# A change to a kernel

A Trainium2 kernel in raw Bass. Each change is traced through the code before it is run; then its result is given, and at the end why.

## The inputs

The reference program's inputs, by name, type and shape:

~~~text
L0_attn_a_x: float32 [2, 2048, 128]
L0_attn_a_Wq: float32 [128, 128]
L0_attn_a_bq: float32 [128]
L0_attn_a_Wk: float32 [128, 128]
L0_attn_a_bk: float32 [128]
L0_attn_a_Wv: float32 [128, 128]
L0_attn_a_bv: float32 [128]
L0_attn_a_Wo: float32 [128, 128]
L0_attn_a_bo: float32 [128]
L0_attn_b_W_up: float32 [128, 128]
L0_attn_b_W_v: float32 [128, 128]
L0_attn_b_W_proj: float32 [128, 128]
L0_attn_b_identity: float32 [128]
L0_attn_b_W_scan_raw: float32 [128, 128]
L0_ffn_Wg: float32 [128, 16]
L0_ffn_w1: float32 [16, 128, 512]
L0_ffn_w2: float32 [16, 512, 128]
~~~

## The kernel

This version passes the check below. Parts that the changes do not touch are left out, as marked.

~~~python
import concourse.bass as bass
from concourse import mybir
from contextlib import ExitStack
fp32 = mybir.dt.float32
bf16 = mybir.dt.bfloat16
i32 = mybir.dt.int32
ALU = mybir.AluOpType
ACT = mybir.ActivationFunctionType
AX = mybir.AxisListType
P = 128
B, T, D = 2, 2048, 128
N = B * T
H = 16
HD = D // H
# ... lines 15 to 17 left out
LEAST = -3e38
NEWTON = (15 / 8, -10 / 8, 3 / 8)
class Steps:
    def __init__(self, engine, semaphore, base=0):
        self.engine, self.semaphore, self.base, self.n = engine, semaphore, base, 0
    def then(self, instruction):
        self.n += 1
        instruction.then_inc(self.semaphore, 1)
        self.engine.wait_ge(self.semaphore, self.base + self.n)
# ... lines 27 to 44 left out
def project(nc, c, x, Wq, bq, Wk, bk, Wv, bv, Wo, bo, Wscan, q_parts, k_parts):
# ... lines 46 to 49 left out
    with ExitStack() as cx:
        def sb(name, shape, dt=fp32):
            return cx.enter_context(nc.sbuf_tensor(name, shape, dt))
        def ps(name, shape=(P, CH)):
            return cx.enter_context(nc.psum_tensor(name, list(shape), fp32))
        sem = stage_semaphores(nc, cx, "project_")
# ... lines 56 to 68 left out
        squares = sb("squares", [P, D])
# ... lines 70 to 73 left out
        psV = [ps(f"psV{u}") for u in range(2)]
        x_loaded = [sem(f"x_loaded{b}") for b in range(B)]
        w_loaded, b_loaded, made = sem("w_loaded"), sem("b_loaded"), sem("made")
# ... lines 77 to 79 left out
        xT_in_psum, xT_copied, v_in_psum, v_done, full_done = (
            sem(n) for n in ("xT_in_psum", "xT_copied", "v_in_psum", "v_done", "full_done"))
# ... lines 82 to 88 left out
        def _(sp):
# ... lines 90 to 97 left out
            sp.dma_start(bv_rows[:], bv.rearrange("(a d) -> a d", a=1).broadcast_to([P, D])).then_inc(b_loaded, 16)
            sp.dma_start(c.bo_rows[:], bo.rearrange("(a d) -> a d", a=1).broadcast_to([P, D])).then_inc(b_loaded, 16)
# ... lines 100 to 109 left out
        def _(pool):
            for t, value in ((c.ident, 0.0), (c.ident_b, 0.0), (c.mask_b, 0.0), (c.mask, 0.0), (c.select, 0.0),
                             (ones, 1.0)):
                nc.gpsimd.memset(t[:], value).then_inc(made, 1)
            pool.wait_ge(made, 6)
            for m in (c.ident, c.ident_b):
                nc.gpsimd.affine_select(out=m[:], in_=m[:], compare_op=ALU.not_equal, fill=1.0, base=0,
                                        pattern=[[-1, P]], channel_multiplier=1).then_inc(made, 1)
            nc.gpsimd.affine_select(out=c.mask_b[:], in_=c.mask_b[:], compare_op=ALU.is_ge, fill=MASKED, base=0,
                                    pattern=[[-1, P]], channel_multiplier=1).then_inc(made, 1)
            nc.gpsimd.affine_select(out=c.mask[:, 3 * P:], in_=c.mask[:, 3 * P:], compare_op=ALU.is_ge,
                                    fill=MASKED, base=0, pattern=[[-1, P]], channel_multiplier=1).then_inc(made, 1)
            for g in range(4):
                pool.wait_ge(made, 10 + g)
                nc.gpsimd.affine_select(out=c.select[:], in_=c.select[:], compare_op=ALU.not_equal, fill=1.0,
                                        base=-32 * g, pattern=[[-1, HD + 1]], channel_multiplier=1).then_inc(made, 1)
            def normalise(ch, u):
# ... lines 127 to 132 left out
                nc.gpsimd.tensor_tensor(xn[u][:], centred[u][:], rstd[sl].unsqueeze(2).broadcast_to([P, TC, D]),
                                        ALU.mult).then_inc(xn_ready, 1)
# ... lines 135 to 145 left out
        def _(dve):
# ... lines 147 to 164 left out
            with dve.Fori(0, NCH // 4) as it:
                for k in range(4):
# ... lines 167 to 178 left out
                    dve.wait_ge(v_in_psum, ch + 3)
                    nc.vector.tensor_tensor(c.V[:, :, bass.ds(ch, 1), :, :].rearrange("p h c i d -> p (c i) h d"),
                                            psV[u][:].rearrange("p (i h d) -> p i h d", i=TC, h=H),
                                            bv_rows[:].rearrange("p (h d) -> p h d", h=H).unsqueeze(1)
                                            .broadcast_to([P, TC, H, HD]), ALU.add).then_inc(v_done, 1)
# ... lines 184 to 186 left out
            nc.vector.tensor_scalar(c.S[:, 0, :], c.S_nat[:], norm[:, 2:3], None, ALU.mult).then_inc(norm_dve, 1)
            dve.wait_ge(norm_pe, 2)
            nc.vector.tensor_copy(c.S[:, 1, :], psT[0][:, 0:D]).then_inc(norm_dve, 1)
            dve.wait_ge(norm_dve, 3)
        @block.scalar
        def _(act):
# ... lines 193 to 196 left out
            nc.scalar.activation(squares[:], c.S_nat[:], ACT.Square, accum_out=norm[:, 0:1]).then_inc(norm_act, 1)
# ... lines 198 to 204 left out
            with act.Fori(0, NCH // 4) as it:
                for k in range(4):
                    ch, u = it * 4 + k, k % 2
                    act.wait_ge(xT_in_psum, ch + 3)
                    act.wait_ge(v_in_psum, ch + 1)
# ... lines 210 to 219 left out
        def _(pe):
            pe.sem_inc(xT_in_psum, 2)
            pe.sem_inc(v_in_psum, 2)
# ... lines 223 to 225 left out
            pe.wait_ge(made, 8)
# ... lines 227 to 234 left out
            with pe.Fori(0, NCH // 4) as it:
                for k in range(4):
# ... lines 237 to 251 left out
                    last.then_inc(v_in_psum, 1)
            pe.wait_ge(norm_dve, 2)
            pe.wait_ge(xT_copied, NCH + 2)
            nc.tensor.transpose(psT[0][:, 0:D], c.S[:, 0, :], c.ident[:]).then_inc(norm_pe, 1)
def constants(nc, cx, c):
    def sb(name, shape, dt=fp32):
        return cx.enter_context(nc.sbuf_tensor(name, shape, dt))
    c.ident = sb("ident", [P, P])
    c.ident_b = sb("ident_b", [P, P], bf16)
    c.X = sb("X", [P, NT, D])
    c.S = sb("S_pair", [P, 2, D])
def attention_tensors(nc, cx, c):
    def sb(name, shape, dt=fp32):
        return cx.enter_context(nc.sbuf_tensor(name, shape, dt))
# ... lines 266 to 273 left out
def attend(nc, c, q_parts, k_parts, max_dram):
    NH = B * H
    NQ = T // P
    G = 4
# ... lines 278 to 280 left out
    ROWS = P
    MROW = P - 2
    STEPS = [(g, kt) for g in range(G) for kt in range(4 * g + 4)]
    NS = len(STEPS)
# ... lines 285 to 293 left out
    with ExitStack() as cx:
        def sb(name, shape, dt=fp32):
            return cx.enter_context(nc.sbuf_tensor(name, shape, dt))
        def ps(name, shape=(P, 512), dt=fp32):
            return cx.enter_context(nc.psum_tensor(name, list(shape), dt))
        sem = stage_semaphores(nc, cx, "attend_")
# ... lines 300 to 327 left out
        ones_loaded, made, zeroed, v_staged = sem("ones_loaded"), sem("made"), sem("zeroed"), sem("v_staged")
# ... lines 329 to 347 left out
        def wait(engine, semaphore, value):
            if not isinstance(value, int) or value > 0:
                engine.wait_ge(semaphore, value)
# ... lines 351 to 358 left out
        def _(sp):
            def load(s, j, r):
                rows, cols = bass.ds(s % H * HD, HD), bass.ds(s // H * T, T)
# ... lines 362 to 387 left out
            sp.wait_ge(made, FILLED)
# ... lines 389 to 400 left out
        def _(pool):
            n = 0
            for t, value in [(t, 0.0) for t in Vp] + [(t, LEAST) for t in chunk_max] + [(probs0, 0.0), (ones_row, 1.0)]:
                nc.gpsimd.memset(t[:], value).then_inc(made, 1)
                n += 1
            pool.wait_ge(made, n)
            for t in Vp:
                nc.gpsimd.memset(t[:, :, HD:HD + 1], 1.0).then_inc(made, 1)
            nc.gpsimd.memset(b_tile[:], NEWTON[1])
            nc.gpsimd.tensor_scalar(a_ident[:], c.ident[:], NEWTON[0], None, ALU.mult).then_inc(made, 1)
            pool.wait_ge(made, n + R + 1)
            assert (n, n + R + 1) == (FILLED, MADE)
            nc.gpsimd.tensor_tensor(c.X[:], c.X[:], c.bo_rows[:].unsqueeze(1).broadcast_to([P, NT, D]), ALU.add)
            def section(s, j, r, exp, nxt):
                if nxt:
                    h, b = (s + 1) % H, (s + 1) // H
                    wait(pool, pv_done, (s - 1) * NBATCH + 1)
                    nc.gpsimd.tensor_copy(Vp[(r + 1) % R][:, :, 0:HD], c.V[:, bass.ds(h, 1), bass.ds(b * 4, 4), :, :]
                                          .rearrange("p h c i d -> p (h c i) d")).then_inc(v_staged, 1)
                if exp:
                    pool.wait_ge(misc_read, reads(s, "A") + 1)
                    nc.gpsimd.tensor_tensor(A_b[:], A[:], b_tile[:], ALU.mult).then_inc(newton_pool, 1)
                    pool.wait_ge(newton_pool, s * 2 + 1)
                    nc.gpsimd.tensor_tensor(Z[:], A_b[:], a_ident[:], ALU.add).then_inc(newton_pool, 1)
            sections(pool, section)
        @block.vector
        def _(dve):
# ... lines 428 to 430 left out
            dve.wait_ge(made, MADE)
            def negate_maxima(s, r, f):
                half = neg_max_b[r][:, f]
                nc.vector.tensor_reduce(neg_max[r][:, f, :], chunk_max[r][:, f * NQ // 2:(f + 1) * NQ // 2, :],
                                        axis=AX.X, op=ALU.max, negate=True).then_inc(neg_max_steps, 1)
# ... lines 436 to 440 left out
            def normalise(s):
                dve.wait_ge(combined, s * G)
# ... lines 443 to 447 left out
            def newton(s):
                dve.wait_ge(newton_mm, s * 3 + 2)
                dve.wait_ge(newton_pool, s * 2 + 2)
                nc.vector.scalar_tensor_tensor(out=Y[:], in0=newton_ps[:, 0:D], scalar=NEWTON[2], in1=Z[:],
                                               op0=ALU.mult, op1=ALU.add).then_inc(misc_read, 1)
            def section(s, j, r, exp, nxt):
                first = isinstance(s, int) and s <= 0
                r1 = (r + 1) % R
                for k, (i, ck) in enumerate(MAXES if nxt else []):
                    dve.wait_ge(max_scored, (s + 1) * NS + (k + 1))
                    scores, out = ps_max[(k + r1) % R], chunk_max[r1][:, i, ck:ck + 1]
                    if ck < i // 4:
                        nc.vector.tensor_reduce(out, scores[:], axis=AX.X, op=ALU.max).then_inc(max_reduced, 1)
                    else:
                        w = (i % 4 + 1) * P
                        dve.sem_inc(diagonals, 1)
                        nc.vector.tensor_tensor_reduce(out=scores[:, 0:w], in0=scores[:, 0:w], in1=c.mask[:, 4 * P - w:],
                                                       scale=1.0, scalar=LEAST, op0=ALU.add, op1=ALU.max,
# ... lines 466 to 483 left out
        def _(act):
            act.wait_ge(made, FILLED)
            def copy_rows(s, j, r, f):
                act.wait_ge(rows_in_psum, s * 2 + (f + 1))
                wait(act, max_rows_stored[f], s * 16)
                nc.scalar.activation(max_rows[f][:], rows_ps, ACT.Copy).then_inc(misc_read, 1)
            def copy_group(s, g):
                batches = s * NBATCH + (GROUP_END[g] + 1)
                act.wait_ge(pv_done, batches)
                wait(act, combined, s * G + (g - 1))
                nc.scalar.activation(O_sb[g % 2][:], ps_o[:], ACT.Copy).then_inc(o_copied, 1)
            def section(s, j, r, exp, nxt):
# ... lines 496 to 499 left out
                for n in range(NBATCH):
                    wait(act, pv_done, s * NBATCH + (1 - NBATCH if n == 0 else n - 3 if n <= 3 else n - 2))
                    for q in range(4):
# ... lines 503 to 507 left out
                        nc.scalar.activation(dst, ps_s[(k + r) % R][:, q0:], ACT.Exp, scale=SCALE).then_inc(exp_done, 1)
# ... lines 509 to 527 left out
        def _(pe):
            pe.wait_ge(made, MADE)
            def score(s, j, r, k):
# ... lines 531 to 538 left out
                wait(pe, exp_done, s * NS + (k - 2))
# ... lines 540 to 546 left out
            def score_for_max(s, j, r, k):
# ... lines 548 to 551 left out
                wait(pe, max_reduced, s * NS + (k - 2))
                nc.tensor.matmul(ps_max[(k + r) % R][:, 0:w], Q[r][0:MROW, i * P:(i + 1) * P],
                                 K[r][0:MROW, ck * QW:ck * QW + w], start=True, stop=True).then_inc(max_scored, 1)
            def products(s, r, n):
# ... lines 556 to 559 left out
                if STEPS[4 * n][1] == 0:
                    wait(pe, o_copied, s * G + g)
# ... lines 562 to 568 left out
            def combine(s, g):
                pe.wait_ge(o_copied, s * G + (g + 1))
# ... lines 571 to 578 left out
            def between(s, j, r, n, exp, nxt):
                first = isinstance(s, int) and s == 0
                j1, r1 = following(j, r)
                def misc(name):
                    wait(pe, misc_read, reads(s, name, nxt))
# ... lines 584 to 611 left out
                if n == 6:
                    nc.tensor.matmul(newton_ps[:, 0:D], c.S[:, 1, :], Y[:], start=True, stop=True)
                    nc.tensor.matmul(newton_ps[:, D:], Y[:], c.S[:, 1, :], start=True, stop=True).then_inc(newton_mm, 1)
# ... lines 615 to 630 left out
def project_out(nc, c):
    TC = 4
    NCH = NT // TC
    with ExitStack() as cx:
        sem = stage_semaphores(nc, cx, "project_out_")
# ... lines 636 to 670 left out
        def _(dve):
            for ch in range(NCH):
                dve.wait_ge(y_in_psum, ch + 1)
                x = c.X[:, ch * TC:(ch + 1) * TC, :].rearrange("p i d -> p (i d)")
                nc.vector.tensor_tensor(x, psY[ch % 2][:], x, ALU.add).then_inc(y_done, 1)
            dve.wait_ge(y_done, NCH)
E_ = 16
F = 512
CAP = (N + E_ - 1) // E_
ROW = D + 2
def moe(nc, c, name, Wg, w1, w2, dispatched, routed):
    J = NT
# ... lines 683 to 688 left out
    with ExitStack() as cx:
        def sb(n, shape, dt=fp32):
            return cx.enter_context(nc.sbuf_tensor(f"{name}_{n}", shape, dt))
        def ps(n, shape):
            return cx.enter_context(nc.psum_tensor(f"{name}_{n}", shape, fp32))
        sem = stage_semaphores(nc, cx, f"{name}_")
        X = c.X
# ... lines 696 to 701 left out
        rows = sb("rows", [P, J, ROW])
        best = sb("best", [P, J])
        work = sb("work", [P, J, E_])
        expd = sb("expd", [P, J, E_])
# ... lines 706 to 710 left out
        earlier = [sb(f"earlier{h}", [P, E_, (h + 1) * JH]) for h in range(2)]
# ... lines 712 to 730 left out
        wg_loaded, made, blanked, blank_made = (sem(n) for n in ("wg_loaded", "made", "blanked", "blank_made"))
# ... lines 732 to 760 left out
        def _(pool):
            nc.gpsimd.memset(blank[:], 0.0).then_inc(blank_made, 1)
            for t in restart:
                nc.gpsimd.memset(t[:], 1.0).then_inc(made, 1)
            nc.gpsimd.memset(up_to[:], 1.0).then_inc(made, 1)
            nc.gpsimd.memset(ones[:], 1.0).then_inc(made, 1)
            nc.gpsimd.memset(onehot[:, 0, :], 0.0).then_inc(made, 1)
            nc.gpsimd.iota(weight[:], pattern=[[0, J], [-1, E_]], base=E_, channel_multiplier=0,
                           allow_small_or_imprecise_dtypes=True).then_inc(made, 1)
            nc.gpsimd.iota(token[:], pattern=[[P, J]], base=0, channel_multiplier=1,
                           allow_small_or_imprecise_dtypes=True).then_inc(made, 1)
            pool.wait_ge(blank_made, 1)
            pool.wait_ge(made, 7)
            nc.gpsimd.iota(blank[:, :, D:D + 1], pattern=[[1, J]], base=N, channel_multiplier=J,
                           allow_small_or_imprecise_dtypes=True).then_inc(blank_made, 1)
            for t in restart:
                nc.gpsimd.memset(t[:, :, 0:1], 0.0).then_inc(made, 1)
            nc.gpsimd.affine_select(out=up_to[:], in_=up_to[:], compare_op=ALU.is_ge, fill=0.0, base=0,
                                    pattern=[[1, P]], channel_multiplier=-1).then_inc(made, 1)
            pool.wait_ge(blanked, 32)
            for half in range(2):
                pool.wait_ge(rows_copied, (half + 1) * NCH // 2)
                pool.wait_ge(slots_ready, 3 * (half + 1))
                for j in range(half * JH, (half + 1) * JH):
                    pool.indirect_dma_start(dispatched, bass.IndirectOffsetOnAxis(ap=slot_i[:, j:j + 1], axis=0),
                                            rows[:, j, :], None).then_inc(scattered, 16)
# ... lines 787 to 795 left out
        def _(dve):
            steps = Steps(dve, steps_done)
            for j in range(J):
                nc.vector.bn_stats(st[:, j:j + 1, :], X[:, j:j + 1, :]).then_inc(stats, 1)
# ... lines 800 to 803 left out
            def normalise(half):
                for ch in range(half * NCH // 2, (half + 1) * NCH // 2):
# ... lines 806 to 808 left out
                    for i in range(TC):
                        j = ch * TC + i
                        nc.vector.tensor_scalar(xs[ch % 4][:, i, :], X[:, j, :], mean[:, j:j + 1], rstd[:, j:j + 1],
                                                ALU.subtract, ALU.mult).then_inc(xs_ready, 1)
            def route(half):
# ... lines 814 to 819 left out
                nc.vector.tensor_tensor(expd[:, tiles], logits[half], best_b, ALU.subtract).then_inc(slots_ready, 1)
# ... lines 821 to 833 left out
                loc1, valid, first_slot, slot, trash, diff, dest, total = (small[:, k, tiles] for k in range(8))
                steps.then(nc.vector.tensor_reduce(loc1, place[:, tiles], axis=AX.X, op=ALU.add))
                nc.vector.tensor_scalar(valid, loc1, float(CAP), None, ALU.is_le)
                nc.vector.tensor_scalar(trash, token[:, tiles], float(N), None, ALU.add)
                steps.then(nc.vector.tensor_scalar(first_slot, rank[:, tiles], -float(CAP), float(E_ * CAP - 1), ALU.mult,
                                                   ALU.add))
                steps.then(nc.vector.tensor_tensor(slot, first_slot, loc1, ALU.add))
                steps.then(nc.vector.tensor_tensor(diff, slot, trash, ALU.subtract))
                steps.then(nc.vector.tensor_tensor(slot, diff, valid, ALU.mult))
                steps.then(nc.vector.tensor_tensor(dest, slot, trash, ALU.add))
                nc.vector.tensor_copy(slot_i[:, tiles], dest).then_inc(slots_ready, 1)
                nc.vector.tensor_copy(rows[:, tiles, D], token[:, tiles])
                dve.wait_ge(exp_done, half + 1)
                steps.then(nc.vector.tensor_reduce(total, work[:, tiles], axis=AX.X, op=ALU.add))
                nc.vector.reciprocal(rows[:, tiles, D + 1], total).then_inc(slots_ready, 1)
                assert steps.n == 5 + (half + 1) * HALF_STEPS
            dve.wait_ge(made, 10)
# ... lines 851 to 854 left out
            for e in range(E_):
# ... lines 856 to 864 left out
                for s in range(S2):
                    nc.vector.tensor_scalar(y[u][:, s, :], psY[u][:, s * D:(s + 1) * D],
                                            d_sb[:, e * S2 + s, D + 1:D + 2], None, ALU.mult).then_inc(y_done, 1)
        @block.scalar
        def _(act):
            act.wait_ge(steps_done, 4)
            nc.scalar.activation(std[:], var[:], ACT.Sqrt).then_inc(std_done, 1)
            def copy_tokens(ch):
# ... lines 873 to 876 left out
                nc.scalar.activation(rows[:, ch * TC:(ch + 1) * TC, 0:D], xs[ch % 4][:], ACT.Copy)\
                  .then_inc(rows_copied, 1)
            def copy_totals(half):
                tiles = slice(half * JH, (half + 1) * JH)
# ... lines 881 to 886 left out
                nc.scalar.activation(work[:, tiles], expd[:, tiles], ACT.Exp).then_inc(exp_done, 1)
# ... lines 888 to 909 left out
        def _(pe):
# ... lines 911 to 925 left out
            def count(half):
                mine = slice(half * JH * E_, (half + 1) * JH * E_)
# ... lines 928 to 932 left out
            pe.wait_ge(made, 10)
# ... lines 934 to 979 left out
LANES = 4
W_LANE = D // LANES
SC = 4
CW = N // SC // P
SHIFTS = [1 << k for k in range(T.bit_length() - 1)]
PAD = SHIFTS[-1]
RMS_EPS = 1e-8
def scan_tensors(nc, cx, c):
    def sb(name, shape, dt=fp32):
        return cx.enter_context(nc.sbuf_tensor(name, shape, dt))
    c.X2 = c.X[:].rearrange("p (c j) d -> p c j d", c=SC)
    c.q = sb("q", [P, SC, CW, D])
    c.v2 = sb("v2", [P, SC, CW, D])
    c.Wproj_T = sb("Wproj_T", [P, D])
    c.L = [sb(f"L{ch}", [P, CW, D]) for ch in range(SC)]
    c.U = [sb(f"U{u}", [P, CW, D]) for u in range(2)]
    c.UT = [sb(f"UT{u}", [P, CW * P]) for u in range(2)]
def token_rows(t, ch):
    return t.rearrange("(c j p) d -> p c j d", c=SC, j=CW)[:, bass.ds(ch, 1), :, :].rearrange("p c j d -> p (c j) d")
def padded_rows(t, ch, shift=0):
    first = ch // (SC // B) * (PAD + T) + PAD + ch % (SC // B) * (CW * P) - shift
    return t[first:first + CW * P, :].rearrange("(j p) d -> p j d", j=CW)
def scan_inputs(nc, c, routed, W_up, W_v, W_proj, identity, scanned):
    with ExitStack() as cx:
        def sb(name, shape, dt=fp32):
            return cx.enter_context(nc.sbuf_tensor(name, shape, dt))
        def ps(name):
            return cx.enter_context(nc.psum_tensor(name, [P, CW * P], fp32))
        sem = stage_semaphores(nc, cx, "scan_inputs_")
# ... lines 1009 to 1015 left out
        psQ, psV = ps("psQ_b"), ps("psV_b")
# ... lines 1017 to 1022 left out
        xn_ready, xT_in_psum, xT_copied, q_in_psum, v_in_psum, q_copied, v_copied = (
            sem(n) for n in ("xn_ready", "xT_in_psum", "xT_copied", "q_in_psum", "v_in_psum", "q_copied", "v_copied"))
        block = cx.enter_context(nc.Block())
        @block.sync
        def _(sp):
            for ch in range(SC):
                sp.dma_start(c.L[ch][:], token_rows(routed, ch)).then_inc(loaded[ch], 16)
            for m, w in enumerate((W_up, W_v, W_proj)):
                sp.dma_start(W_nat[:, m, :], w).then_inc(w_loaded, 16)
            sp.dma_start(ident_row[:], identity.rearrange("(a d) -> a d", a=1).broadcast_to([P, D]))\
              .then_inc(identity_loaded, 16)
            sp.wait_ge(identity_loaded, 16)
            for t in scanned:
                for b in range(B):
                    pads = t[b * (PAD + T):b * (PAD + T) + PAD, :].rearrange("(p j) d -> p j d", j=PAD // P)
                    sp.dma_start(pads, ident_row[:].unsqueeze(1).broadcast_to([P, PAD // P, D])).then_inc(padded, 16)
# ... lines 1039 to 1044 left out
        def _(pool):
            for ch in range(SC):
                pool.wait_ge(loaded[ch], 16)
                nc.gpsimd.tensor_tensor(c.X2[:, ch], c.X2[:, ch], c.L[ch][:], ALU.add).then_inc(summed, 1)
        @block.vector
        def _(dve):
# ... lines 1051 to 1053 left out
            tiles = c.X
            for ch in range(SC):
                dve.wait_ge(summed, ch + 1)
                for j in range(CW):
                    i = ch * CW + j
# ... lines 1059 to 1064 left out
            def normalise(ch):
                if ch >= 2:
                    dve.wait_ge(xT_in_psum, ch - 1)
                for j in range(CW):
                    i = ch * CW + j
                    last = nc.vector.tensor_scalar(c.U[ch % 2][:, j, :], c.X2[:, ch, j, :], mean[:, i:i + 1],
                                                   rstd[:, i:i + 1], ALU.subtract, ALU.mult)
# ... lines 1072 to 1074 left out
            for ch in range(SC):
                if ch + 2 < SC:
                    normalise(ch + 2)
                dve.wait_ge(v_in_psum, ch + 1)
                nc.vector.tensor_copy(c.v2[:, ch].rearrange("p j d -> p (j d)"), psV[:]).then_inc(v_copied, 1)
            dve.wait_ge(v_copied, SC)
        @block.scalar
        def _(act):
            act.wait_ge(stat_steps, 4)
            nc.scalar.activation(std[:], var[:], ACT.Sqrt).then_inc(std_done, 1)
            def copy_tokens(ch):
                act.wait_ge(xT_in_psum, ch + 1)
                if ch >= 2:
                    act.wait_ge(v_in_psum, ch - 1)
                nc.scalar.activation(c.UT[ch % 2][:], psT[ch % 2][:], ACT.Copy).then_inc(xT_copied, 1)
# ... lines 1090 to 1096 left out
        def _(pe):
# ... lines 1098 to 1102 left out
            def turn(ch):
# ... lines 1104 to 1106 left out
                for j in range(CW):
                    last = nc.tensor.transpose(psT[ch % 2][:, j * P:(j + 1) * P], c.U[ch % 2][:, j, :], c.ident[:])
                last.then_inc(xT_in_psum, 1)
            turn(0)
            for ch in range(SC):
                if ch + 1 < SC:
                    turn(ch + 1)
                pe.wait_ge(xT_copied, ch + 1)
                for m, (dst, read, ready) in enumerate(((psQ, q_copied, q_in_psum), (psV, v_copied, v_in_psum))):
                    if ch >= 1:
                        pe.wait_ge(read, ch)
                    for j in range(CW):
                        last = nc.tensor.matmul(dst[:, j * D:(j + 1) * D], c.UT[ch % 2][:, j * P:(j + 1) * P],
                                                W_T[:, m, :], start=True, stop=True)
                    last.then_inc(ready, 1)
def scan(nc, c, scanned):
    LA, LW, CE = LANES, W_LANE, CW * D
    NS = len(SHIFTS)
    G = NS * SC
    ROWS = CW * LA
    HC = CW // 2
    LAG = 3
    with ExitStack() as cx:
        def sb(name, shape, dt=fp32):
            return cx.enter_context(nc.sbuf_tensor(name, shape, dt))
        def ps(name, width):
            return cx.enter_context(nc.psum_tensor(name, [P, width], fp32))
# ... lines 1134 to 1140 stand in the diff
        best = sb("best_score", [P, LA * CW])
# ... lines 1142 to 1157 stand in the diff
        u_in_psum, uT_copied, v_in_psum = (sem(n) for n in ("u_in_psum", "uT_copied", "v_in_psum"))
        zT_in_psum, zT_copied, z_in_psum, z_done = (
            sem(n) for n in ("zT_in_psum", "zT_copied", "z_in_psum", "z_done"))
        squared, total_sq_done, ss_done, eps_done, ms_done, rs_log, rs_done = (
            sem(n) for n in ("squared", "total_sq_done", "ss_done", "eps_done", "ms_done", "rs_log", "rs_done"))
        block = cx.enter_context(nc.Block())
        def chunks(engine, section):
            for ch in range(SC):
                section(ch, 0, ch, True)
            with engine.Fori(1, NS) as s:
                for ch in range(SC):
                    section(s * SC + ch, s, ch, True)
            for k in range(LAG):
                section(G + k, NS, k, False)
        def wait(engine, semaphore, value):
            if not isinstance(value, int) or value > 0:
                engine.wait_ge(semaphore, value)
        def reached(g, lag):
            return not isinstance(g, int) or 0 <= g - lag < G
        @block.sync
        def _(sp):
            for ch in range(SC):
                sp.dma_start(c.L[ch][:], padded_rows(scanned[0], ch, SHIFTS[0])).then_inc(l_loaded[ch], 16)
            for s in range(NS - 1):
                for ch in range(SC):
                    sp.wait_ge(x_new, s * SC + ch + 1)
                    sp.dma_start(padded_rows(scanned[(s + 1) % 2], ch), c.q[:, ch]).then_inc(x_stored[ch], 16)
# ... lines 1185 to 1229 stand in the diff
                    dve.wait_ge(best_done, g)
                    nc.vector.tensor_tensor(shifted[:], scores, best[:].unsqueeze(2).broadcast_to([P, LA * CW, LA]),
                                            ALU.subtract).then_inc(shifted_done, 1)
                    dve.wait_ge(exp_done, g)
# ... lines 1234 to 1260 stand in the diff
            def section(g, s, ch, head):
                u, v = ch % 2, 1 - ch % 2
                def copy_z(half):
                    cols = slice(half * CE // 2, (half + 1) * CE // 2)
                    act.wait_ge(zT_in_psum, (g - 2) * 2 + (half + 1))
                    nc.scalar.activation(zT[:, cols], psZT[:, cols], ACT.Copy).then_inc(zT_copied, 1)
                def copy_u(half):
                    cols = slice(half * CE // 2, (half + 1) * CE // 2)
                    act.wait_ge(u_in_psum, g * 2 + (half + 1))
                    nc.scalar.activation(c.UT[u][:, cols], psU[:], ACT.Copy).then_inc(uT_copied, 1)
                if reached(g, 1):
# ... lines 1272 to 1284 stand in the diff
                    for half in range(2):
                        act.wait_ge(z_in_psum, (g - 2) * 2 + (half + 1))
                        last = nc.scalar.activation(squares[:, half * ROWS // 2:(half + 1) * ROWS // 2]
                                                    .rearrange("p r d -> p (r d)"),
                                                    psZ[:, half * CE // 2:(half + 1) * CE // 2], ACT.Square)
                    last.then_inc(squared, 1)
                if head:
                    copy_u(1)
                if reached(g, 2):
                    act.wait_ge(ms_done, g - 1)
                    nc.scalar.activation(log_ms[:], lane_ms[:], ACT.Ln).then_inc(rs_log, 1)
                    act.wait_ge(rs_log, g - 1)
                    wait(act, z_done, g - 2)
                    nc.scalar.activation(rs[:], log_ms[:], ACT.Exp, scale=-0.5).then_inc(rs_done, 1)
            chunks(act, section)
        @block.tensor
        def _(pe):
# ... lines 1302 to 1309 stand in the diff
                                                is_transpose=True)
                    last.then_inc(sT_in_psum, 1)
                def turn_scores():
                    pe.wait_ge(sT_copied, g)
                    wait(pe, shifted_done, g - 1)
                    nc.tensor.transpose(psS[:, P:2 * P], scores_T[:], c.ident[:]).then_inc(s_in_psum, 1)
                def sum_z(tiles):
                    for j in tiles:
                        for m in range(LA):
                            last = nc.tensor.matmul(psZT[:, j * P:(j + 1) * P], weighted[u][:, j * LA + m, :, :].rearrange("p l d -> p (l d)"), c.ident[:],
                                                    start=m == 0, stop=m == LA - 1, is_transpose=True)
                    if tiles[-1] in (HC - 1, CW - 1):
                        last.then_inc(zT_in_psum, 1)
                def turn_z(half):
                    pe.wait_ge(zT_copied, (g - 2) * 2 + (half + 1))
                    for j in range(half * HC, (half + 1) * HC):
                        last = nc.tensor.transpose(psZ[:, j * D:(j + 1) * D], zT[:, j * P:(j + 1) * P], c.ident[:])
                    last.then_inc(z_in_psum, 1)
                def sum_u(half):
                    wait(pe, uT_copied, g * 2 + half)
                    for j in range(half * HC, (half + 1) * HC):
                        for k, t in enumerate((c.L[ch][:, j, :], c.q[:, ch, j, :])):
                            last = nc.tensor.matmul(psU[:, j % HC * P:(j % HC + 1) * P], t, c.ident[:], start=k == 0,
                                                    stop=k == 1, is_transpose=True)
                    last.then_inc(u_in_psum, 1)
# ... lines 1335 to 1341 stand in the diff
                    turn_scores()
                if reached(g, 2):
                    sum_z(range(HC // 2, HC))
                if head:
                    pe.wait_ge(l_loaded[ch], s * 16 + 16)
# ... lines 1347 to 1364 stand in the diff
        def ps(name):
            return cx.enter_context(nc.psum_tensor(name, [P, CW * P], fp32))
        sem = stage_semaphores(nc, cx, "scan_outputs_")
        psT = [ps(f"psT_o{u}") for u in range(2)]
        psY = [ps(f"psY_o{u}") for u in range(2)]
        gated, gT_in_psum, gT_copied, y_in_psum, y_done = (
            sem(n) for n in ("gated", "gT_in_psum", "gT_copied", "y_in_psum", "y_done"))
        block = cx.enter_context(nc.Block())
        @block.gpsimd
        def _(pool):
            for ch in range(SC):
                if ch >= 2:
                    pool.wait_ge(gT_in_psum, ch - 1)
                nc.gpsimd.tensor_tensor(c.U[ch % 2][:], c.q[:, ch], c.v2[:, ch], ALU.mult).then_inc(gated, 1)
        @block.tensor
        def _(pe):
            for ch in range(SC):
                pe.wait_ge(gated, ch + 1)
                if ch >= 2:
                    pe.wait_ge(gT_copied, ch - 1)
                for j in range(CW):
                    last = nc.tensor.transpose(psT[ch % 2][:, j * P:(j + 1) * P], c.U[ch % 2][:, j, :], c.ident[:])
                last.then_inc(gT_in_psum, 1)
# ... lines 1388 to 1390 left out
                for j in range(CW):
                    last = nc.tensor.matmul(psY[ch % 2][:, j * D:(j + 1) * D], c.UT[ch % 2][:, j * P:(j + 1) * P],
# ... lines 1393 to 1395 left out
        def _(act):
            for ch in range(SC):
# ... lines 1398 to 1400 left out
                nc.scalar.activation(c.UT[ch % 2][:], psT[ch % 2][:], ACT.Copy).then_inc(gT_copied, 1)
        @block.vector
        def _(dve):
            for ch in range(SC):
                dve.wait_ge(y_in_psum, ch + 1)
                nc.vector.tensor_tensor(c.X2[:, ch].rearrange("p j d -> p (j d)"), psY[ch % 2][:],
                                        c.X2[:, ch].rearrange("p j d -> p (j d)"), ALU.add).then_inc(y_done, 1)
            dve.wait_ge(y_done, SC)
def final_sum(nc, c, routed, out):
    with ExitStack() as cx:
        r_sb = [cx.enter_context(nc.sbuf_tensor(f"r_last{ch}", [P, CW, D], fp32)) for ch in range(SC)]
        sem = stage_semaphores(nc, cx, "final_sum_")
# ... lines 1413 to 1424 left out
        def _(dve):
            for ch in range(SC):
                dve.wait_ge(loaded[ch], 16)
                nc.vector.tensor_tensor(r_sb[ch][:], c.X[:, ch * CW:(ch + 1) * CW, :], r_sb[ch][:], ALU.add)\
# ... lines 1429 to 1474 left out
~~~

## The check

Each version is built for the chip and then run in the instruction-level simulator with its race detector on. The run must end, and the outputs must be finite and agree with the reference within bounds. A version can fail by a data race, a semaphore race, a deadlock, NaN or inf, wrong values, a read of memory that it has not written, or a refusal by the build. The simulator fills memory that was never written with NaN and refuses most reads of bytes that still belong to an earlier tile.

## Change 1, to the kernel above

~~~diff
--- before.py
+++ after.py
@@ -1134,7 +1134,6 @@
         sem = stage_semaphores(nc, cx, "scan_")
         lane_products = [sb(f"lane_products{u}", [P, LA, ROWS, LW]) for u in range(2)]
         weighted = [sb(f"weighted{u}", [P, ROWS, LA, LW]) for u in range(2)]
-        z_normed = sb("z_normed", [P, CW, D])
         squares = sb("z_squares", [P, ROWS, LW])
         zT = sb("zT", [P, CE])
         scores_T = sb("scores_T", [P, P])
@@ -1142,16 +1141,16 @@
         shifted = sb("shifted_scores", [P, LA * CW, LA])
         expd = sb("exp_scores", [P, LA, ROWS])
         total = sb("total", [P, LA, CW])
-        total_sq = [sb(f"total_sq{u}", [P, LA, CW]) for u in range(2)]
         ss, with_eps, lane_ms, log_ms, rs = (sb(n, [P, CW, LA]) for n in ("ss", "with_eps", "lane_ms", "log_ms", "rs"))
-        lane_sq = sb("lane_sq", [P, CW, LA])
         psV, psZT, psZ = (ps(n, CE) for n in ("psV_s", "psZT", "psZ"))
         psU, psS = ps("psU", CE // 2), ps("psS", CE // 2)
         scores = psS[:, P:2 * P].rearrange("p (r m) -> p r m", m=LA)
+        total_sq = [psS[:, 2 * P + u * ROWS:2 * P + (u + 1) * ROWS].rearrange("p (l j) -> p l j", l=LA) for u in range(2)]
+        lane_sq = psS[:, 3 * P:3 * P + ROWS].rearrange("p (j l) -> p j l", l=LA)
         l_loaded = [sem(f"l_loaded{ch}") for ch in range(SC)]
         x_stored = [sem(f"x_stored{ch}") for ch in range(SC)]
         made = sem("made_s")
-        p_pool, p_dve, x_new = (sem(n) for n in ("p_pool", "p_dve", "x_new"))
+        p_done, x_new = sem("p_done"), sem("x_new")
         sT_in_psum, sT_copied, s_in_psum = (sem(n) for n in ("sT_in_psum", "sT_copied", "s_in_psum"))
         best_done, shifted_done, exp_done, total_done, weighed = (
             sem(n) for n in ("best_done", "shifted_done", "exp_done", "total_done", "weighed"))
@@ -1185,45 +1184,38 @@
                     sp.wait_ge(x_stored[ch], 16 * (s + 1))
                     sp.dma_start(c.L[ch][:], padded_rows(scanned[(s + 1) % 2], ch, SHIFTS[s + 1]))\
                       .then_inc(l_loaded[ch], 16)
-        def lane_product(engine, ch, l, out):
-            return engine.tensor_tensor(
+        def lane_product(ch, l, out):
+            return nc.gpsimd.tensor_tensor(
                 out[:, l].rearrange("p (j m) d -> p j m d", m=LA),
                 c.L[ch][:, :, l * LW:(l + 1) * LW].unsqueeze(2).broadcast_to([P, CW, LA, LW]),
                 c.q[:, ch].rearrange("p j (m d) -> p j m d", m=LA), ALU.mult)
         @block.gpsimd
         def _(pool):
-            for l in range(LA):
-                nc.gpsimd.memset(lane_sq[:, :, l], (l + 1) ** 2 / LW).then_inc(made, 1)
             def section(g, s, ch, head):
-                if reached(g, 3):
-                    pool.wait_ge(z_done, g - 2)
-                    nc.gpsimd.tensor_tensor(c.q[:, (ch - 3) % SC], c.L[(ch - 3) % SC][:], z_normed[:], ALU.add)\
-                      .then_inc(x_new, 1)
                 if head:
-                    out = lane_products[ch % 2]
                     pool.wait_ge(l_loaded[ch], s * 16 + 16)
                     wait(pool, sT_in_psum, g - 1)
-                    lane_product(nc.gpsimd, ch, 1, out)
-                    lane_product(nc.gpsimd, ch, 2, out)
-                    lane_product(nc.gpsimd, ch, 3, out).then_inc(p_pool, 1)
+                    for l in range(LA):
+                        last = lane_product(ch, l, lane_products[ch % 2])
+                    last.then_inc(p_done, 1)
             chunks(pool, section)
-            pool.wait_ge(x_new, G)
         @block.vector
         def _(dve):
+            for l in range(LA):
+                nc.vector.memset(lane_sq[:, :, l], (l + 1) ** 2 / LW).then_inc(made, 1)
             dve.wait_ge(made, LA)
             def section(g, s, ch, head):
                 u, v = ch % 2, 1 - ch % 2
                 if reached(g, 3):
                     dve.wait_ge(rs_done, g - 2)
-                    wait(dve, x_new, g - 3)
-                    nc.vector.tensor_tensor(z_normed[:].rearrange("p j (l d) -> p (j l) d", l=LA),
+                    nc.vector.tensor_tensor(psZ[:].rearrange("p (r d) -> p r d", d=LW),
                                             psZ[:].rearrange("p (r d) -> p r d", d=LW),
                                             rs[:].rearrange("p j l -> p (j l)").unsqueeze(2)
                                             .broadcast_to([P, ROWS, LW]), ALU.mult).then_inc(z_done, 1)
-                if head:
-                    dve.wait_ge(l_loaded[ch], s * 16 + 16)
-                    wait(dve, sT_in_psum, g - 1)
-                    lane_product(nc.vector, ch, 0, lane_products[u]).then_inc(p_dve, 1)
+                    dve.wait_ge(z_done, g - 2)
+                    nc.vector.tensor_tensor(c.q[:, (ch - 3) % SC].rearrange("p j d -> p (j d)"), psZ[:],
+                                            c.L[(ch - 3) % SC][:].rearrange("p j d -> p (j d)"), ALU.add)\
+                      .then_inc(x_new, 1)
                 if reached(g, 1):
                     dve.wait_ge(s_in_psum, g)
                     nc.vector.tensor_reduce(best[:], scores, axis=AX.X, op=ALU.max).then_inc(best_done, 1)
@@ -1234,27 +1226,29 @@
                     nc.vector.tensor_reduce(total[:].rearrange("p l j -> p (l j)"),
                                             expd[:].rearrange("p l (j m) -> p (l j) m", m=LA), axis=AX.X, op=ALU.add)\
                       .then_inc(total_done, 1)
-                    dve.wait_ge(v_in_psum, g)
                     wait(dve, zT_in_psum, (g - 2) * 2)
-                    nc.vector.tensor_tensor(weighted[v][:],
-                                            expd[:].rearrange("p l r -> p r l").unsqueeze(3).broadcast_to([P, ROWS, LA, LW]),
-                                            psV[:].rearrange("p (r d) -> p r d", d=LW).unsqueeze(2)
-                                            .broadcast_to([P, ROWS, LA, LW]), ALU.mult).then_inc(weighed, 1)
-                    dve.wait_ge(total_done, g)
-                    nc.vector.scalar_tensor_tensor(out=total_sq[v][:], in0=total[:], scalar=LW * RMS_EPS, in1=total[:],
-                                                   op0=ALU.mult, op1=ALU.mult).then_inc(total_sq_done, 1)
+                    for half in range(2):
+                        rows = slice(half * ROWS // 2, (half + 1) * ROWS // 2)
+                        dve.wait_ge(v_in_psum, (g - 1) * 2 + (half + 1))
+                        nc.vector.tensor_tensor(weighted[v][:, rows],
+                                                expd[:, :, rows].rearrange("p l r -> p r l").unsqueeze(3)
+                                                .broadcast_to([P, ROWS // 2, LA, LW]),
+                                                psV[:, half * CE // 2:(half + 1) * CE // 2]
+                                                .rearrange("p (r d) -> p r d", d=LW).unsqueeze(2)
+                                                .broadcast_to([P, ROWS // 2, LA, LW]), ALU.mult).then_inc(weighed, 1)
                 if reached(g, 2):
                     dve.wait_ge(squared, g - 1)
                     nc.vector.tensor_reduce(ss[:].rearrange("p j l -> p (j l)"), squares[:], axis=AX.X, op=ALU.add)\
                       .then_inc(ss_done, 1)
                     dve.wait_ge(ss_done, g - 1)
                     dve.wait_ge(total_sq_done, g - 1)
-                    nc.vector.tensor_tensor(with_eps[:], ss[:], total_sq[u][:].rearrange("p l j -> p j l"), ALU.add)\
+                    nc.vector.tensor_tensor(with_eps[:], ss[:], total_sq[u].rearrange("p l j -> p j l"), ALU.add)\
                       .then_inc(eps_done, 1)
                     dve.wait_ge(eps_done, g - 1)
                     wait(dve, rs_log, g - 2)
-                    nc.vector.tensor_tensor(lane_ms[:], with_eps[:], lane_sq[:], ALU.mult).then_inc(ms_done, 1)
+                    nc.vector.tensor_tensor(lane_ms[:], with_eps[:], lane_sq, ALU.mult).then_inc(ms_done, 1)
             chunks(dve, section)
+            dve.wait_ge(x_new, G)
         @block.scalar
         def _(act):
             act.preload_act_table_set("natural_log_exp_and_others")
@@ -1272,13 +1266,18 @@
                     act.wait_ge(sT_in_psum, g)
                     nc.scalar.activation(scores_T[:], psS[:, 0:P], ACT.Copy).then_inc(sT_copied, 1)
                     act.wait_ge(shifted_done, g)
-                    wait(act, weighed, g - 1)
+                    wait(act, weighed, g * 2 - 2)
                     nc.scalar.activation(expd[:].rearrange("p l r -> p (l r)"), shifted[:].rearrange("p r m -> p (r m)"),
                                          ACT.Exp, scale=LW ** -0.5).then_inc(exp_done, 1)
                 if reached(g, 2):
                     copy_z(0)
                 if head:
                     copy_u(0)
+                if reached(g, 1):
+                    act.wait_ge(total_done, g)
+                    wait(act, eps_done, g - 2)
+                    nc.scalar.activation(total_sq[v], total[:], ACT.Square, scale=(LW * RMS_EPS) ** 0.5)\
+                      .then_inc(total_sq_done, 1)
                 if reached(g, 2):
                     copy_z(1)
                     wait(act, ss_done, g - 2)
@@ -1302,8 +1301,7 @@
             def section(g, s, ch, head):
                 u, v = ch % 2, 1 - ch % 2
                 def sum_scores():
-                    pe.wait_ge(p_dve, g)
-                    pe.wait_ge(p_pool, g)
+                    pe.wait_ge(p_done, g)
                     products = lane_products[v][:].rearrange("p l r d -> p (l r) d")
                     for d in range(LW):
                         last = nc.tensor.matmul(psS[:, 0:P], products[:, :, d], c.ident[:], start=d == 0, stop=d == LW - 1,
@@ -1335,7 +1333,7 @@
                 if reached(g, 1):
                     sum_scores()
                 if reached(g, 2):
-                    pe.wait_ge(weighed, g - 1)
+                    pe.wait_ge(weighed, g * 2 - 2)
                     wait(pe, zT_copied, (g - 2) * 2)
                     sum_z(range(0, HC // 2))
                 if reached(g, 1):
@@ -1347,18 +1345,18 @@
                     sum_u(0)
                 if reached(g, 2):
                     sum_z(range(HC, CW))
-                    wait(pe, z_done, g - 2)
+                    wait(pe, x_new, g - 2)
                     turn_z(0)
                     turn_z(1)
                 if head:
                     sum_u(1)
-                    wait(pe, weighed, g)
-                    for j in range(CW):
-                        if j % HC == 0:
-                            pe.wait_ge(uT_copied, g * 2 + j // HC + 1)
-                        last = nc.tensor.matmul(psV[:, j * D:(j + 1) * D], c.UT[u][:, j * P:(j + 1) * P], c.S[:, 0, :],
-                                                start=True, stop=True)
-                    last.then_inc(v_in_psum, 1)
+                    for half in range(2):
+                        wait(pe, weighed, g * 2 + (half - 1))
+                        pe.wait_ge(uT_copied, g * 2 + (half + 1))
+                        for j in range(half * HC, (half + 1) * HC):
+                            last = nc.tensor.matmul(psV[:, j * D:(j + 1) * D], c.UT[u][:, j * P:(j + 1) * P],
+                                                    c.S[:, 0, :], start=True, stop=True)
+                        last.then_inc(v_in_psum, 1)
             chunks(pe, section)
 def scan_outputs(nc, c):
     with ExitStack() as cx:
~~~

### Trace

1. The diff, hunk by hunk.
 - Allocations: `z_normed`, SBUF `total_sq` and SBUF `lane_sq` go. `total_sq` and `lane_sq` become slices of `psS`. `p_pool` and `p_dve` become `p_done`.
 - Pool: does all four lane products, and loses the q update and the lane_sq memset.
 - DVE: memsets `lane_sq`, scales `psZ` in place, writes `c.q`, splits the weighting into halves, and no longer computes `total_sq`.
 - ACT: the `weighed` wait is doubled, and `total_sq` becomes a Square after `copy_u(0)`.
 - PE: `p_done`, doubled `weighed` counts, `x_new` in place of `z_done`, and psV produced in halves.

2. Sizes. CW = 4096/4/128 = 8, CE = 1024, ROWS = 32, HC = 4, G = NS*SC. `psS` is 512 fp32, exactly one 2 KiB bank. The columns are 0..127 for the transposed scores, 128..255 for `scores`, 256..319 for the two `total_sq`, and 384..415 for `lane_sq`. All are in bounds and disjoint. psV, psZT and psZ take two banks each; psU and psS take one each: eight, as before. SBUF shrinks.

3. Operand legality. Do any DVE instructions now take two PSUM inputs? The z product reads `psZ` and SBUF `rs`; the q sum reads `psZ` and `c.L`; the weighting reads `expd` and `psV`; `with_eps` reads `ss` and `total_sq`; `lane_ms` reads `with_eps` and `lane_sq`. Each has one. Everything written to PSUM is fp32. Pool touches only `c.L`, `c.q` and `lane_products`, all SBUF. Legal.

4. Pool counts. Section g ends with `p_done` = g+1. PE's `pe.wait_ge(p_done, g)` in section g covers chunk g-1. The buffer `lane_products[ch % 2]` was last read by `sum_scores` in section g-1, which brings `sT_in_psum` to g-1, and Pool waits for that. Pool's read of the new `c.q` is covered by `l_loaded`, whose load follows `x_stored`, which follows `x_new`.

5. z and q. DVE section g brings `z_done` and `x_new` to g-2. The in-place product waits `rs_done, g - 2`; the sum waits `z_done, g - 2`. PE's `turn_z` waits `x_new, g - 2`, so it overwrites psZ only after both reads. The last section, G+2, gives `x_new` = G, which `dve.wait_ge(x_new, G)` meets.

6. Weighting. DVE section g ends with `weighed` = 2g. Trip g=1: `v_in_psum` 1 then 2, which PE section 0 supplies. PE section 1 waits `weighed` 1 before half 0 and 2 before half 1. Each half of psV is one bank (512 fp32), so writer and reader stay on separate banks. `sum_z` waits 2g-2, the whole previous section. ACT's exp waits 2g-2 before overwriting `expd`. No cycle: DVE section g needs PE section g-1 and, of PE section g, `turn_scores` and `turn_z`, which come before the psV matmuls at its end, and only those need the weighting of DVE section g.

7. `total_sq` values. Square of (LW*eps)^0.5 * total equals the old product. ACT section g writes slot v after `total_done` g. The previous reader of slot v is `with_eps` in section g-1, at `eps_done` = g-2, which ACT awaits. DVE reads slot u after `total_sq_done` g-1. ACT against DVE within the bank: ACT's Square for section g precedes `squared` g-1 in ACT's FIFO, and `with_eps` waits for that; the next Square waits for `total_done` g+1, after `lane_ms`. ACT against DVE closes.

8. Now PE against DVE on the psS bank. The PSUM page of the Trainium skill says a TensorE write and a VectorE read of one bank and quadrant collide whatever the addresses, so disjoint columns do not help. Which DVE reads of psS are new? `with_eps` and `lane_ms`, at the end of each DVE section. The old ones were the max and subtract of `scores`, earlier than the weighting. PE writes psS in `sum_scores` (start of section g) and `turn_scores`.

9. `turn_scores` in section g waits `sT_copied` g, which ACT gives in section g after its section g-1 wait `act.wait_ge(ms_done, g - 1)`, there g-2, set by `lane_ms` of DVE section g-1. That one is ordered.

10. `sum_scores` in section g: its printed body is `pe.wait_ge(p_done, g)`, then LW matmuls into `psS[:, 0:P]`, then `sT_in_psum`. Is it after `lane_ms` of section g-1? Take g=4, so DVE section 3.
 - PE section 3 waits `x_new` 1 (start of DVE section 3), `weighed` 6 (end of the weighting in DVE section 3) and `uT_copied` 8 (ACT's `copy_u(1)` in section 3).
 - In ACT, `copy_u(1)` comes after `squared` 2 and before the `ms_done` wait.
 - After `squared` 2, DVE still has the `ss` reduce, `with_eps` and `lane_ms` to run.
 - `p_done` 4 comes from Pool section 3, which waits `l_loaded[3]` and `sT_in_psum` 2, neither dependent on DVE section 3.
 Nothing makes PE wait for `eps_done` or `ms_done` of DVE section 3.

11. Does timing separate them? After `squared`, DVE runs a 1024-element reduce per partition and then the two psS reads, each with a wait. PE needs one 512-column ACT copy and four matmuls before `sum_scores` begins 32 transposing matmuls. The two stretches are of like length, so overlap is plausible, and it recurs at every section from g=3 on. In the old code these operands were in SBUF, and the `weighed` wait covered every DVE read of psS.

12. The start: DVE's memset of `lane_sq` writes psS and raises `made`, whose only printed wait in this stage is DVE's. PE section 1's `sum_scores` waits only for `p_done` 1, and PE section 0 skips its `weighed` waits (values -1 and 0). So this pair is unordered too, though distant in time. The transposes' start flag clears bits, not data, so `lane_sq` keeps its values.

13. Weighing: the counts, values, operands and space hold. The open place is the psS bank, where `with_eps` and `lane_ms` of section g-1 meet `sum_scores` of section g with no wait between them. The memset pair at the start is a lesser instance. The forecast is a data race as a PSUM bank conflict; the remaining doubt is whether the detector judges by bank or by bytes.

Verdict before the run: it fails with a data race (chance of passing: 23 in 100).

### Result

The version failed with a data race.

~~~text
PsumBankConflict: PSUM bank conflict (core 0): PE WRITE(psS) and the earlier DVE WRITE(psS) both use PSUM bank 7, partitions 0-31, and nothing orders them: the earlier instruction is DVE instruction #2455 and engine PE is only synchronized with DVE instructions through #2451.
Prior Instruction I-6931 : DVE Memset out=[dt.float32@psS_set+387:[[512, 128], [4, 8]]] mode=Const constant=1056964608  update:S[scan_made_s]++1
Current Instruction I-7460 :  PE Matmult wait:S[scan_p_done]>=1 out=[dt.float32@psS_set:[[512, 128], [1, 128]]] in=[dt.float32@ident_set:[[128, 128], [1, 128]], dt.float32@lane_products0_set:[[4096, 128], [32, 128]]] start_tensor_calc=True stop_tensor_calc=False is_transpose=True tile_size=(128, 128) tile_position=(0, 0) 
~~~

## Why change 1 failed

Another version passed the same check. Against the failing version (the hunks that bear on the fault; one other is left out):

~~~diff
--- before.py
+++ after.py
@@ -1134,22 +1134,19 @@
         sem = stage_semaphores(nc, cx, "scan_")
         lane_products = [sb(f"lane_products{u}", [P, LA, ROWS, LW]) for u in range(2)]
         weighted = [sb(f"weighted{u}", [P, ROWS, LA, LW]) for u in range(2)]
-        squares = sb("z_squares", [P, ROWS, LW])
+        squares = [sb(f"z_squares{u}", [P, CW, LA, LW + 1]) for u in range(2)]
         zT = sb("zT", [P, CE])
         scores_T = sb("scores_T", [P, P])
         best = sb("best_score", [P, LA * CW])
         shifted = sb("shifted_scores", [P, LA * CW, LA])
         expd = sb("exp_scores", [P, LA, ROWS])
         total = sb("total", [P, LA, CW])
-        ss, with_eps, lane_ms, log_ms, rs = (sb(n, [P, CW, LA]) for n in ("ss", "with_eps", "lane_ms", "log_ms", "rs"))
+        mean_sq, log_ms, rs = (sb(n, [P, CW, LA]) for n in ("mean_sq", "log_ms", "rs"))
         psV, psZT, psZ = (ps(n, CE) for n in ("psV_s", "psZT", "psZ"))
         psU, psS = ps("psU", CE // 2), ps("psS", CE // 2)
         scores = psS[:, P:2 * P].rearrange("p (r m) -> p r m", m=LA)
-        total_sq = [psS[:, 2 * P + u * ROWS:2 * P + (u + 1) * ROWS].rearrange("p (l j) -> p l j", l=LA) for u in range(2)]
-        lane_sq = psS[:, 3 * P:3 * P + ROWS].rearrange("p (j l) -> p j l", l=LA)
         l_loaded = [sem(f"l_loaded{ch}") for ch in range(SC)]
         x_stored = [sem(f"x_stored{ch}") for ch in range(SC)]
-        made = sem("made_s")
         p_done, x_new = sem("p_done"), sem("x_new")
         sT_in_psum, sT_copied, s_in_psum = (sem(n) for n in ("sT_in_psum", "sT_copied", "s_in_psum"))
         best_done, shifted_done, exp_done, total_done, weighed = (
@@ -1201,9 +1197,6 @@
             chunks(pool, section)
         @block.vector
         def _(dve):
-            for l in range(LA):
-                nc.vector.memset(lane_sq[:, :, l], (l + 1) ** 2 / LW).then_inc(made, 1)
-            dve.wait_ge(made, LA)
             def section(g, s, ch, head):
                 u, v = ch % 2, 1 - ch % 2
                 if reached(g, 3):
@@ -1238,15 +1231,10 @@
                                                 .broadcast_to([P, ROWS // 2, LA, LW]), ALU.mult).then_inc(weighed, 1)
                 if reached(g, 2):
                     dve.wait_ge(squared, g - 1)
-                    nc.vector.tensor_reduce(ss[:].rearrange("p j l -> p (j l)"), squares[:], axis=AX.X, op=ALU.add)\
-                      .then_inc(ss_done, 1)
-                    dve.wait_ge(ss_done, g - 1)
-                    dve.wait_ge(total_sq_done, g - 1)
-                    nc.vector.tensor_tensor(with_eps[:], ss[:], total_sq[u].rearrange("p l j -> p j l"), ALU.add)\
-                      .then_inc(eps_done, 1)
-                    dve.wait_ge(eps_done, g - 1)
                     wait(dve, rs_log, g - 2)
-                    nc.vector.tensor_tensor(lane_ms[:], with_eps[:], lane_sq, ALU.mult).then_inc(ms_done, 1)
+                    nc.vector.tensor_reduce(mean_sq[:].rearrange("p j l -> p (j l)"),
+                                            squares[u][:].rearrange("p j l d -> p (j l) d"), axis=AX.X, op=ALU.add)\
+                      .then_inc(ms_done, 1)
             chunks(dve, section)
             dve.wait_ge(x_new, G)
         @block.scalar
@@ -1275,23 +1263,23 @@
                     copy_u(0)
                 if reached(g, 1):
                     act.wait_ge(total_done, g)
-                    wait(act, eps_done, g - 2)
-                    nc.scalar.activation(total_sq[v], total[:], ACT.Square, scale=(LW * RMS_EPS) ** 0.5)\
-                      .then_inc(total_sq_done, 1)
+                    wait(act, ms_done, g - 2)
+                    for l in range(LA):
+                        nc.scalar.activation(squares[v][:, :, l, LW], total[:, l, :], ACT.Square,
+                                             scale=(l + 1) * RMS_EPS ** 0.5)
                 if reached(g, 2):
                     copy_z(1)
-                    wait(act, ss_done, g - 2)
-                    for half in range(2):
-                        act.wait_ge(z_in_psum, (g - 2) * 2 + (half + 1))
-                        last = nc.scalar.activation(squares[:, half * ROWS // 2:(half + 1) * ROWS // 2]
-                                                    .rearrange("p r d -> p (r d)"),
-                                                    psZ[:, half * CE // 2:(half + 1) * CE // 2], ACT.Square)
+                    act.wait_ge(z_in_psum, (g - 2) * 2 + 2)
+                    for l in range(LA):
+                        last = nc.scalar.activation(squares[u][:, :, l, 0:LW],
+                                                    psZ[:].rearrange("p (j l d) -> p j l d", l=LA, d=LW)[:, :, l, :],
+                                                    ACT.Square, scale=(l + 1) * LW ** -0.5)
                     last.then_inc(squared, 1)
                 if head:
                     copy_u(1)
                 if reached(g, 2):
                     act.wait_ge(ms_done, g - 1)
-                    nc.scalar.activation(log_ms[:], lane_ms[:], ACT.Ln).then_inc(rs_log, 1)
+                    nc.scalar.activation(log_ms[:], mean_sq[:], ACT.Ln).then_inc(rs_log, 1)
                     act.wait_ge(rs_log, g - 1)
                     wait(act, z_done, g - 2)
                     nc.scalar.activation(rs[:], log_ms[:], ACT.Exp, scale=-0.5).then_inc(rs_done, 1)
~~~

`lane_sq` became a slice of `psS`, filled by four DVE memsets, `nc.vector.memset(lane_sq[:, :, l], (l + 1) ** 2 / LW)`. The prior instruction starts at 387 = 384 + 3 with step 4 and writes 0.5 = 16/32, so it is the `l = 3` memset. The current one waits `scan_p_done` >= 1 and writes `psS` from column 0: the first `sum_scores` matmul, in section 1.

The memsets raise `made`, but only `dve.wait_ge(made, LA)` waits on it. In section 0 PE's `weighed` waits have targets -1 and 0 and are skipped, and Pool's first products do not depend on DVE. PE is therefore synchronised only through DVE #2451, short of #2455. The columns are disjoint, but the message goes by bank and partitions.

Formerly Pool filled an SBUF `lane_sq`. The repair deletes the memsets and both `psS` slices, folding the lane factor into the ACT squares' `scale`. DVE then touches `psS` only for max and subtract, before the weighting that PE awaits. That cures it.

The PSUM skill page states the rule: accesses by two engines to one bank and quadrant at once raise `PSUM_COLLISION`. A chip would be harmed if they overlapped. Here loads and four Pool products come first, so overlap of this pair is unlikely (not run).

The trace in hindsight. The forecast was right. Step 12 decided it: no wait joins the `lane_sq` memset to section 1's `sum_scores`. Step 13 misranks it: "The memset pair at the start is a lesser instance"; it is the pair reported. The result settles step 13's doubt about bank or bytes: bank 7, partitions 0-31, with disjoint columns. The second fault, `with_eps` and `lane_ms` against the next section's `sum_scores` (steps 8 to 10), recounts correctly (1, 6, 8 and 4 at g=4) but was not run, since the check stopped earlier. The passing version lacks it: `mean_sq` is reduced from SBUF `squares`. Step 11's "of like length" is a guess about timing. Step 7's "ACT against DVE closes" is false for the memsets: ACT's section 1 read of `psS[:, 0:P]` into `scores_T` waits only for `sT_in_psum`, which PE raises without waiting for them, so that pair is unordered too.

To carry over. When small operands move from SBUF into spare columns of a PSUM bank that TensorE writes, list every access by another engine to that bank, one-time memsets included, and find the wait ordering each against the matmuls. Disjoint columns do not excuse it, and first-trip waits with targets of zero or less order nothing.
